# A change to a kernel

A Trainium2 kernel in Tile for eight cores. Each change is traced through the code before it is run; then its result is given, and at the end why.

## The inputs

From the reference program:

~~~python
kernel_name = 'mk_seq_preln_d1_jaxref_r4_49629d'
~~~

The reference program's inputs, by name, type and shape, before any split over the cores:

~~~text
L0_attn_x: bfloat16 [16, 512, 256]
L0_attn_wq: bfloat16 [256, 256]
L0_attn_bq: bfloat16 [256]
L0_attn_wk: bfloat16 [256, 256]
L0_attn_bk: bfloat16 [256]
L0_attn_wv: bfloat16 [256, 256]
L0_attn_bv: bfloat16 [256]
L0_attn_wbeta: bfloat16 [256, 16]
L0_attn_bbeta: bfloat16 [16]
L0_attn_wo: bfloat16 [256, 256]
L0_attn_bo: bfloat16 [256]
L0_attn_w1: bfloat16 [256, 1024]
L0_attn_b1: bfloat16 [1024]
L0_attn_w2: bfloat16 [1024, 256]
L0_attn_b2: bfloat16 [256]
L0_attn_ln1_scale: bfloat16 [256]
L0_attn_ln2_scale: bfloat16 [256]
L0_ffn_weight: bfloat16 [256, 256]
L0_ffn_disha: bfloat16 [64, 256]
~~~

## The kernel

This version passes the check below.

~~~python
import numpy as np
import ml_dtypes
import concourse.bass as bass
import concourse.tile as tile
from concourse import mybir
from concourse.kernels.custom_comms import mesh
BF = mybir.dt.bfloat16
F32 = mybir.dt.float32
I32 = mybir.dt.int32
AF = mybir.ActivationFunctionType
OP = mybir.AluOpType
AX = mybir.AxisListType
P = 128
MAGIC = float(0x5F3759DF)
LAG = 12.0
def input_shard_spec():
    return {"L0_attn_x": (("core_a", "core_b", "hbm"), None, None)}
def _consts():
    p = np.arange(P)
    c = np.zeros((P, 672), np.float32)
    c[:, 0:128] = np.eye(P)
    c[0, 128:256] = 1.0
    t = np.arange(32)
    c[:, 256:288] = (p[:, None] % 32 <= t[None, :]).astype(np.float32)
    c[:, 288:416] = (p[:, None] // 16 == p[None, :] // 16).astype(np.float32)
    tt = np.arange(16)
    c[:, 416:672] = -(tt[None, :] <= tt[:, None]).astype(np.float32).reshape(1, 256)
    f = np.zeros((P, 2), np.float32)
    f[:, 0] = (p % 32 < 16).astype(np.float32)
    f[:, 1] = (p % 32 >= 16).astype(np.float32)
    return c.astype(ml_dtypes.bfloat16), f
def kernel(tc, ins, outs):
    nc = tc.nc
    out = outs[0]
    x = ins["L0_attn_x"]
    g = {k[3:]: v for k, v in ins.items()}
    cb, cf = _consts()
    cb_d = nc.inline_tensor(cb)
    cf_d = nc.inline_tensor(cf)
    U4, H = 4, 16
    NS = U4 * H
    from contextlib import ExitStack
    with ExitStack() as es:
        W = es.enter_context(tc.tile_pool(name="w", bufs=1))
        S = es.enter_context(tc.tile_pool(name="s", bufs=2))
        S1 = es.enter_context(tc.tile_pool(name="s1", bufs=1))
        S4 = es.enter_context(tc.tile_pool(name="s4", bufs=4))
        PB = es.enter_context(tc.tile_pool(name="pb", bufs=7, space=bass.MemoryType.PSUM))
        PZ = es.enter_context(tc.tile_pool(name="pz", bufs=1, space=bass.MemoryType.PSUM))
        def bank(dt=F32):
            n = 512 if dt == F32 else 1024
            return PB.tile([P, n], dt, name="bank", tag="bank")
        xs = []
        for s in range(2):
            xt = W.tile([P, U4, 256], BF, name=f"x{s}")
            for b in range(2):
                (nc.sync if b == 0 else nc.scalar).dma_start(out=xt[:, 2 * b:2 * b + 2, :], in_=x[b, 256 * s:256 * s + 256].rearrange("(i p) d -> p i d", p=P))
            xs.append(xt)
            if s == 0:
                cst = W.tile([P, 672], BF, name="cst")
                nc.sync.dma_start(out=cst[:], in_=cb_d[:])
                wraw = W.tile([P, 2, 784], BF, name="wraw")
                lnb = W.tile([P, 14], BF, name="lnb")
                nc.scalar.dma_start(out=lnb[:, 0:2], in_=g["attn_ln1_scale"].rearrange("(k p) -> p k", p=P))
                for nm, o, n in (("attn_wq", 0, 256), ("attn_wk", 256, 256), ("attn_wv", 512, 256), ("attn_wbeta", 768, 16)):
                    nc.sync.dma_start(out=wraw[:, :, o:o + n], in_=g[nm].rearrange("(k p) n -> p k n", p=P))
        ident = cst[:, 0:128]
        onesrow = cst[:, 128:256]
        cmask = cst[:, 256:288]
        dmask = cst[:, 288:416]
        tmask = cst[:, 416:672]
        brow = W.tile([P, 528], BF, name="brow")
        brow2 = W.tile([P, 512], BF, name="brow2")
        nc.vector.memset(brow[:].bitcast(F32), 0.0)
        nc.gpsimd.memset(brow2[:], 0.0)
        for nm, o, n in (("attn_bk", 0, 256), ("attn_bv", 256, 256), ("attn_bbeta", 512, 16)):
            nc.scalar.dma_start(out=brow[0:1, o:o + n], in_=g[nm].rearrange("(o n) -> o n", o=1))
        nc.scalar.dma_start(out=lnb[:, 12:14], in_=g["attn_bq"].rearrange("(k p) -> p k", p=P))
        csf = W.tile([P, 2], F32, name="csf")
        nc.scalar.dma_start(out=csf[:], in_=cf_d[:])
        nc.scalar.dma_start(out=lnb[:, 2:4], in_=g["attn_ln2_scale"].rearrange("(k p) -> p k", p=P))
        nc.scalar.dma_start(out=lnb[:, 4:12], in_=g["attn_b1"].rearrange("(m p) -> p m", p=P))
        for nm, o in (("attn_bo", 0), ("attn_b2", 256)):
            nc.scalar.dma_start(out=brow2[0:1, o:o + 256], in_=g[nm].rearrange("(o n) -> o n", o=1))
        wo = W.tile([P, 2, 256], BF, name="wo")
        nc.sync.dma_start(out=wo[:], in_=g["attn_wo"].rearrange("(k p) n -> p k n", p=P))
        w1 = W.tile([P, 2, 1024], BF, name="w1")
        nc.sync.dma_start(out=w1[:], in_=g["attn_w1"].rearrange("(k p) n -> p k n", p=P))
        w2 = W.tile([P, 8, 256], BF, name="w2")
        nc.sync.dma_start(out=w2[:], in_=g["attn_w2"].rearrange("(k p) n -> p k n", p=P))
        wf = W.tile([P, 2, 256], BF, name="wf")
        nc.sync.dma_start(out=wf[:], in_=g["ffn_weight"].rearrange("(k p) n -> p k n", p=P))
        dsh = W.tile([P, 256], BF, name="dsh")
        nc.sync.dma_start(out=dsh[0:64, :], in_=g["ffn_disha"][:, :])
        nc.sync.dma_start(out=dsh[64:128, :], in_=g["ffn_disha"][:, :])
        lnf = W.tile([P, 14], F32, name="lnf")
        nc.vector.tensor_copy(out=lnf[:, 0:2], in_=lnb[:, 0:2])
        wqkv = W.tile([P, 2, 784], BF, name="wqkv")
        perm = lambda t_, o: t_[:, o:o + 16]
        for k in range(2):
            nc.vector.tensor_scalar(out=wqkv[:, k, 0:768], in0=wraw[:, k, 0:768], scalar1=lnf[:, k:k + 1], scalar2=None, op0=OP.mult)
            nc.vector.tensor_scalar(out=wqkv[:, k, 768:784].rearrange("p (j g q) -> p g j q", j=4, g=2), in0=wraw[:, k, 768:784].rearrange("p (g j q) -> p g j q", g=2, j=4), scalar1=lnf[:, k:k + 1], scalar2=None, op0=OP.mult)
        bbs = W.tile([P, 16], BF, name="bbs")
        nc.vector.tensor_copy(out=bbs[:].rearrange("p (j g q) -> p g j q", j=4, g=2), in_=brow[:, 512:528].rearrange("p (g j q) -> p g j q", g=2, j=4))
        nc.vector.tensor_copy(out=lnf[:, 2:14], in_=lnb[:, 2:14])
        Tbd = W.tile([P, NS, 128], BF, name="Tbd")
        Gbd = W.tile([P, NS, 128], BF, name="Gbd")
        Pbs = [W.tile([P, NS, 128], BF, name=f"Pb{s}") for s in range(2)]
        for t_ in (Gbd, Tbd, Pbs[0], Pbs[1]):
            nc.gpsimd.memset(t_[:].rearrange("p n t -> p (n t)").bitcast(F32), 0.0)
        def rsqrt(xin, n, tag, iters=2):
            y = S.tile([P, n], F32, name="rs_y" + tag)
            t = S.tile([P, n], F32, name="rs_t" + tag)
            nc.vector.tensor_scalar(out=y[:].bitcast(I32), in0=xin.bitcast(I32), scalar1=-0.5, scalar2=MAGIC, op0=OP.mult, op1=OP.add)
            for _ in range(iters):
                nc.vector.tensor_tensor(out=t[:], in0=xin, in1=y[:], op=OP.mult)
                nc.vector.scalar_tensor_tensor(out=t[:], in0=t[:], scalar=-0.5, in1=y[:], op0=OP.mult, op1=OP.mult)
                nc.vector.scalar_tensor_tensor(out=y[:], in0=t[:], scalar=1.5, in1=y[:], op0=OP.add, op1=OP.mult)
            return y
        state = {}
        pz = PZ.tile([P, 64], F32, name="pz")
        def front(s):
            mv = S.tile([P, U4, 2], F32, name="mv")
            for u in range(U4):
                st = S4.tile([P, 6], F32, name="st")
                nc.vector.bn_stats(out=st[:], in_=xs[s][:, u, :])
                nc.vector.bn_aggr(out=mv[:, u, :], in_=st[:])
            ve = S.tile([P, 2, U4], F32, name="ve")
            nc.vector.tensor_scalar(out=ve[:, 0, :], in0=mv[:, :, 1], scalar1=1e-5, scalar2=None, op0=OP.add)
            nc.vector.tensor_scalar(out=ve[:, 1, :], in0=mv[:, :, 1], scalar1=1.0 + 1e-6, scalar2=1e-11, op0=OP.mult, op1=OP.add)
            rs2 = rsqrt(ve[:].rearrange("p a u -> p (a u)"), 2 * U4, "a")
            rstd, rc = rs2[:, 0:U4], rs2[:, U4:2 * U4]
            x1 = W.tile([P, U4, 256], BF, name=f"x1_{s}")
            h = S1.tile([P, U4, 256], BF, name="h")
            for u in range(U4):
                nc.vector.tensor_scalar(out=h[:, u, :], in0=xs[s][:, u, :], scalar1=mv[:, u, 0:1], scalar2=rc[:, u:u + 1], op0=OP.subtract, op1=OP.mult)
                nc.gpsimd.tensor_scalar(out=x1[:, u, :], in0=xs[s][:, u, :], scalar1=mv[:, u, 0:1], scalar2=rstd[:, u:u + 1], op0=OP.subtract, op1=OP.mult)
            yield 1.5
            hT = S1.tile([P, 2, 512], BF, name="hT")
            for k in range(2):
                pt = bank(BF)
                for u in range(U4):
                    nc.tensor.transpose(pt[:, u * 128:(u + 1) * 128], h[:, u, k * 128:(k + 1) * 128], ident)
                nc.scalar.copy(out=hT[:, k, :], in_=pt[:, 0:512])
            yield 2
            KV = W.tile([P, U4, 2, 256], BF, name=f"KV{s}")
            ss = S.tile([P, U4, H], F32, name="ss")
            for u in range(U4):
                p1 = bank()
                for k in range(2):
                    nc.tensor.matmul(p1[:], lhsT=hT[:, k, u * 128:(u + 1) * 128], rhs=wqkv[:, k, 256:768], start=(k == 0), stop=False)
                nc.tensor.matmul(p1[:], lhsT=onesrow, rhs=brow[:, 0:512], start=False, stop=True)
                nc.scalar.copy(out=KV[:, u, :, :].rearrange("p a e -> p (a e)"), in_=p1[:])
                ksq = S.tile([P, 256], BF, name="ksq")
                nc.scalar.activation(out=ksq[:], in_=p1[:, 0:256], func=AF.Square)
                nc.vector.tensor_reduce(out=ss[:, u, :], in_=ksq[:].rearrange("p (h e) -> p h e", e=16), axis=AX.X, op=OP.add)
            yield 4
            pbt = bank()
            for u in range(U4):
                sl = slice(u * 16, u * 16 + 16)
                for k in range(2):
                    nc.tensor.matmul(pbt[:, sl], lhsT=hT[:, k, u * 128:(u + 1) * 128], rhs=wqkv[:, k, 768:784], start=(k == 0), stop=False)
                nc.tensor.matmul(pbt[:, sl], lhsT=onesrow, rhs=bbs[:], start=False, stop=True)
            bt = S.tile([P, NS], F32, name="bt")
            nc.scalar.activation(out=bt[:], in_=pbt[:, 0:64], func=AF.Tanh, scale=0.5)
            beta = S.tile([P, NS], BF, name="beta")
            nc.vector.tensor_scalar(out=beta[:], in0=bt[:], scalar1=0.5, scalar2=0.5, op0=OP.mult, op1=OP.add)
            ssf = ss[:].rearrange("p u h -> p (u h)")
            yk = rsqrt(ssf, NS, "k")
            nk = S.tile([P, U4, H], F32, name="nk")
            nkf = nk[:].rearrange("p u h -> p (u h)")
            nc.vector.tensor_tensor(out=nkf, in0=ssf, in1=yk[:], op=OP.mult)
            nc.vector.tensor_scalar(out=nkf, in0=nkf, scalar1=1e-6, scalar2=None, op0=OP.add)
            nc.vector.reciprocal(out=nkf, in_=nkf)
            for u in range(U4):
                kv_ = KV[:, u, 0, :].rearrange("p (h e) -> p h e", e=16)
                nc.vector.tensor_tensor(out=kv_, in0=kv_, in1=nk[:, u, :].unsqueeze(2).broadcast_to([P, H, 16]), op=OP.mult)
            yield 5
            KQT = W.tile([P, 2, 2, 512], BF, name=f"KQT{s}")
            KTm = S1.tile([P, 2, 2, 512], BF, name="KTm")
            for gi in range(2):
                pq = bank()
                for k in range(2):
                    nc.tensor.matmul(pq[:], lhsT=wqkv[:, k, gi * 128:(gi + 1) * 128], rhs=hT[:, k, :], start=(k == 0), stop=(k == 1))
                nc.scalar.activation(out=KQT[:, gi, 1, :], in_=pq[:], func=AF.Identity, bias=lnf[:, 12 + gi:13 + gi])
            pt = bank(BF)
            for gi in range(2):
                for u in range(U4):
                    nc.tensor.transpose(pt[:, gi * 512 + u * 128:gi * 512 + (u + 1) * 128], KV[:, u, 0, gi * 128:(gi + 1) * 128], ident)
            nc.scalar.copy(out=KQT[:, :, 0, :], in_=pt[:].rearrange("p (g n) -> p g n", g=2))
            for q in range(2):
                nc.vector.tensor_scalar(out=KTm[:, q, :, :], in0=KQT[:, :, 0, :], scalar1=csf[:, q:q + 1], scalar2=None, op0=OP.mult)
            yield 3
            Gc = S1.tile([P, NS, 32], BF, name="Gc")
            Pc = S1.tile([P, NS, 32], BF, name="Pc")
            for up in range(2):
                gb = [bank() for _ in range(4)]
                yield 0
                for u2 in range(2):
                    u = up * 2 + u2
                    for gq in range(4):
                        gi, q = gq // 2, gq % 2
                        for r in range(4):
                            tk = slice(u * 128 + 32 * r, u * 128 + 32 * r + 32)
                            for j in range(4):
                                sl = slice(32 * j, 32 * j + 32)
                                nc.tensor.matmul(gb[j][32 * r:32 * r + 32, (u2 * 4 + gq) * 64:(u2 * 4 + gq + 1) * 64].rearrange("p (a t) -> p a t", a=2),
                                                 lhsT=KTm[sl, q, gi, tk], rhs=KQT[sl, gi, :, tk], start=True, stop=True)
                for j in range(4):
                    src = gb[j][:].rearrange("p (u m a t) -> p u m a t", u=2, m=4, a=2)
                    dv = lambda t_: t_.rearrange("p (u j m) t -> p u j m t", u=4, j=4)[:, 2 * up:2 * up + 2, j, :, :]
                    nc.scalar.copy(out=dv(Gc[:]), in_=src[:, :, :, 0, :])
                    nc.vector.tensor_tensor(out=dv(Pc[:]), in0=src[:, :, :, 1, :], in1=cmask.unsqueeze(1).unsqueeze(1).broadcast_to([P, 2, 4, 32]), op=OP.mult)
            for r in range(4):
                nc.sync.dma_start(out=Pbs[s][32 * r:32 * r + 32, :, 32 * r:32 * r + 32], in_=Pc[32 * r:32 * r + 32, :, :])
            yield 6
            bl_p = bank(BF)
            for hf in range(2):
                sl = slice(64 * hf, 64 * hf + 64)
                nc.tensor.transpose(bl_p[sl, 0:64], beta[sl, :], cst[sl, 64 * hf:64 * hf + 64])
            nbl = S.tile([P, 4, 16], BF, name="nbl")
            nc.vector.tensor_scalar(out=nbl[:].rearrange("p u t -> p (u t)"), in0=bl_p[:, 0:64], scalar1=-1.0, scalar2=None, op0=OP.mult)
            BM = S1.tile([P, 16, 4, 16], BF, name="BM")
            for u in range(4):
                nc.gpsimd.tensor_tensor(out=BM[:, :, u, :], in0=tmask.rearrange("p (t j) -> p t j", t=16), in1=nbl[:, u, :].unsqueeze(1).broadcast_to([P, 16, 16]), op=OP.mult)
            AL = S1.tile([P, 16, 16, 4], BF, name="AL")
            for par in range(2):
                gl = bank(BF)
                for t in range(16):
                    for hf in range(2):
                        sl = slice(64 * hf, 64 * hf + 64)
                        nc.tensor.transpose(gl[sl, t * 64:(t + 1) * 64], Gc[sl, :, par * 16 + t], cst[sl, 64 * hf:64 * hf + 64])
                glv = gl[:].rearrange("p (t c q s) -> p c t q s", t=16, c=2, q=2)
                for c2 in range(2):
                    nc.vector.tensor_tensor(out=AL[:, :, :, c2 * 2 + par], in0=glv[:, c2, :, par, :], in1=nbl[:, c2 * 2 + par, :].unsqueeze(2).broadcast_to([P, 16, 16]), op=OP.mult)
            nc.gpsimd.memset(AL[:].rearrange("p t s u -> p (t s) u")[:, 0:256:17, :], 1.0)
            yield 5
            for t in range(1, 15):
                n = 15 - t
                tmp = S.tile([P, 56 * 4], BF, name="tmp")
                tv = tmp[:, 0:n * t * 4].rearrange("p (s j u) -> p s j u", s=n, j=t)
                nc.vector.tensor_tensor(out=tv, in0=AL[:, t + 1:16, t, :].unsqueeze(2).broadcast_to([P, n, t, 4]), in1=AL[:, t, 0:t, :].unsqueeze(1).broadcast_to([P, n, t, 4]), op=OP.mult)
                nc.vector.tensor_tensor(out=AL[:, t + 1:16, 0:t, :], in0=AL[:, t + 1:16, 0:t, :], in1=tv, op=OP.add)
            yield 8
            TL = S1.tile([P, 16, 4, 16], BF, name="TL")
            nc.vector.tensor_tensor(out=TL[:], in0=AL[:].rearrange("p t s u -> p t u s"), in1=BM[:], op=OP.mult)
            tp = bank(BF)
            for t in range(16):
                for hf in range(2):
                    sl = slice(64 * hf, 64 * hf + 64)
                    nc.tensor.transpose(tp[sl, t * 64:(t + 1) * 64], TL[sl, t, :, :].rearrange("p u s -> p (u s)"), cst[sl, 64 * hf:64 * hf + 64])
            Tc = S1.tile([P, NS, 2, 16], BF, name="Tc")
            for q in range(2):
                nc.scalar.activation(out=Tc[:, :, q, :], in_=tp[:].rearrange("p (t n) -> p n t", t=16), func=AF.Copy, scale=csf[:, q:q + 1])
            if s == 1:
                yield "X0"
            for r in range(4):
                nc.sync.dma_start(out=Gbd[32 * r:32 * r + 16, :, 32 * r + 16:32 * r + 32], in_=Gc[32 * r:32 * r + 16, :, 16:32])
            for r in range(4):
                nc.sync.dma_start(out=Tbd[32 * r:32 * r + 32, :, 32 * r:32 * r + 32], in_=Tc[32 * r:32 * r + 32, :, :, :].rearrange("p n q t -> p n (q t)"))
            yield 9
            Xf = S.tile([P, U4, 2, 256], BF, name="Xf")
            hslot = lambda hh: (hh % 8) // 2 * 4 + hh // 8 * 2 + hh % 2
            for u in range(U4):
                yield 2.5 if u else 0
                X0 = S.tile([P, 2, 256], BF, name="X0")
                B1 = S.tile([P, 2, 256], BF, name="B1")
                cv = lambda t_, hh: t_.rearrange("p (a e) -> p a e", a=2)[:, :, hh * 16:(hh + 1) * 16]
                fl = lambda t_: t_.rearrange("p a e -> p (a e)")
                pa = bank()
                for hh in range(H):
                    nc.tensor.matmul(cv(pa[:], hh), lhsT=Tbd[:, u * 16 + hslot(hh), :], rhs=KV[:, u, :, hh * 16:(hh + 1) * 16], start=True, stop=True)
                nc.scalar.mul(out=fl(X0[:]), in_=pa[:], mul=-1.0)
                pb_ = bank()
                nc.tensor.matmul(pb_[:], lhsT=ident, rhs=fl(KV[:, u, :, :]), start=True, stop=False)
                for hh in range(H):
                    nc.tensor.matmul(cv(pb_[:], hh), lhsT=Gbd[:, u * 16 + hslot(hh), :], rhs=X0[:, :, hh * 16:(hh + 1) * 16], start=False, stop=(hh == H - 1))
                nc.vector.tensor_copy(out=fl(B1[:]), in_=pb_[:])
                pc = bank()
                for hh in range(H):
                    nc.tensor.matmul(cv(pc[:], hh), lhsT=Tbd[:, u * 16 + hslot(hh), :], rhs=B1[:, :, hh * 16:(hh + 1) * 16], start=True, stop=True)
                nc.scalar.copy(out=fl(Xf[:, u, :, :]), in_=pc[:])
            done.add(f"X{s}")
            yield 10
            WTn = S.tile([P, 2, 512], BF, name="WTn")
            pt = bank(BF)
            for gi in range(2):
                for u in range(U4):
                    nc.tensor.transpose(pt[:, gi * 512 + u * 128:gi * 512 + (u + 1) * 128], Xf[:, u, 0, gi * 128:(gi + 1) * 128], ident)
            nc.scalar.mul(out=WTn[:].rearrange("p g n -> p (g n)"), in_=pt[:], mul=-1.0)
            yield 2
            Fb = S1.tile([P, 8, 4, 128], BF, name="Fb")
            Dc = S1.tile([P, 8, 4, 16], BF, name="Dc")
            for i2 in range(2):
                yield 4 if i2 else 0
                fb = [bank() for _ in range(4)]
                for bg in range(4):
                    b, gi = bg // 2, bg % 2
                    gs = slice(gi * 128, gi * 128 + 128)
                    for r in range(4):
                        qs = slice(32 * r, 32 * r + 32)
                        u = b * 2 + i2
                        nc.tensor.matmul(fb[r][:, bg * 128:(bg + 1) * 128], lhsT=Xf[qs, u, 0, gs], rhs=KV[qs, u, 0, gs], start=True, stop=True)
                for r in range(4):
                    nc.vector.scalar_tensor_tensor(out=Fb[:, i2 * 4 + r, :, :], in0=fb[r][:].rearrange("p (m n) -> p m n", m=4), scalar=-1.0, in1=dmask.unsqueeze(1).broadcast_to([P, 4, 128]), op0=OP.mult, op1=OP.mult)
                db = [bank() for _ in range(4)]
                for bg in range(4):
                    b, gi = bg // 2, bg % 2
                    u = b * 2 + i2
                    for j in range(4):
                        hs = slice(gi * 128 + 32 * j, gi * 128 + 32 * j + 32)
                        for r in range(4):
                            qs = slice(32 * r, 32 * r + 32)
                            nc.tensor.matmul(db[r][32 * j:32 * j + 32, bg * 32:(bg + 1) * 32], lhsT=KV[qs, u, 0, hs], rhs=Xf[qs, u, 1, hs], start=True, stop=True)
                for r in range(4):
                    dt_ = S.tile([P, 4, 16], F32, name="dt")
                    dv = db[r][:, 0:128].rearrange("p (m a e) -> p m a e", m=4, a=2)
                    nc.scalar.activation(out=dt_[:], in_=dv[:, :, 0, :], func=AF.Copy, scale=csf[:, 0:1])
                    nc.vector.scalar_tensor_tensor(out=Dc[:, i2 * 4 + r, :, :], in0=dv[:, :, 1, :], scalar=csf[:, 1:2], in1=dt_[:], op0=OP.mult, op1=OP.add)
            state[s] = dict(x1=x1, KV=KV, KQT=KQT, Xf=Xf, WTn=WTn, Fb=Fb, Dc=Dc)
        Zall = W.tile([P, 17, 64], BF, name="Zall")
        nc.gpsimd.memset(Zall[:, 0, :], 0.0)
        def scan(s):
            Fb, Dc = state[s]["Fb"], state[s]["Dc"]
            for cc in range(8):
                c = 8 * s + cc
                if c == 15:
                    break
                yield 0.7
                nc.tensor.matmul(pz[:], lhsT=ident, rhs=Dc[:, cc, :, :].rearrange("p m e -> p (m e)"), start=(c == 0), stop=True, skip_group_check=True)
                if c:
                    for bg in range(4):
                        nc.tensor.matmul(pz[:, bg * 16:(bg + 1) * 16], lhsT=Fb[:, cc, bg, :], rhs=Zall[:, c, bg * 16:(bg + 1) * 16], start=False, stop=True, skip_group_check=True)
                nc.vector.tensor_copy(out=Zall[:, c + 1, :], in_=pz[:])
        def attn_out(s):
            st = state[s]
            Xf, WTn, KQT, x1 = st["Xf"], st["WTn"], st["KQT"], st["x1"]
            Zw = S1.tile([P, 8, 4, 8, 16], BF, name="Zw")
            for cc in range(8):
                nc.gpsimd.tensor_tensor(out=Zw[:, cc, :, :, :], in0=Zall[:, 8 * s + cc, :].rearrange("p (m e) -> p m e", e=16).unsqueeze(2).broadcast_to([P, 4, 8, 16]),
                                        in1=dmask.rearrange("p (h e) -> p h e", e=16).unsqueeze(1).broadcast_to([P, 4, 8, 16]), op=OP.mult)
            yield 2
            ab = S1.tile([P, U4, 256], BF, name="ab")
            sa = S.tile([P, U4], F32, name="sa")
            st["ab"], st["sa"] = ab, sa
            for u in range(U4):
                b, i2 = u // 2, u % 2
                yield 2.5 if u else 0
                pu = bank()
                zs = lambda r, gi: Zw[:, i2 * 4 + r, b * 2 + gi, :, :].rearrange("p h e -> p (h e)")
                first = lambda r: s == 0 and i2 == 0 and r == 0
                nc.tensor.matmul(pu[:, 0:256], lhsT=ident, rhs=Xf[:, u, 1, :], start=True, stop=True, skip_group_check=True)
                for gi in range(2):
                    for r in range(4):
                        if not first(r):
                            nc.tensor.matmul(pu[32 * r:32 * r + 32, gi * 128:(gi + 1) * 128], lhsT=WTn[:, gi, u * 128 + 32 * r:u * 128 + 32 * r + 32], rhs=zs(r, gi), start=False, stop=True, skip_group_check=True)
                Uc = S.tile([P, 256], BF, name="Uc")
                nc.scalar.copy(out=Uc[:], in_=pu[:, 0:256])
                po = bank()
                for hh in range(H):
                    nc.tensor.matmul(po[:, hh * 16:(hh + 1) * 16], lhsT=Pbs[s][:, u * 16 + hslot_(hh), :], rhs=Uc[:, hh * 16:(hh + 1) * 16], start=(hh == 0), stop=True, skip_group_check=True)
                for gi in range(2):
                    for r in range(4):
                        if not first(r):
                            nc.tensor.matmul(po[32 * r:32 * r + 32, gi * 128:(gi + 1) * 128], lhsT=KQT[:, gi, 1, u * 128 + 32 * r:u * 128 + 32 * r + 32], rhs=zs(r, gi), start=False, stop=True, skip_group_check=True)
                ob = S.tile([P, 256], BF, name="ob")
                nc.scalar.copy(out=ob[:], in_=po[:, 0:256])
                pt = bank(BF)
                for k in range(2):
                    nc.tensor.transpose(pt[:, k * 128:(k + 1) * 128], ob[:, k * 128:(k + 1) * 128], ident)
                oT = S.tile([P, 2, 128], BF, name="oT")
                nc.vector.tensor_copy(out=oT[:].rearrange("p k t -> p (k t)"), in_=pt[:, 0:256])
                pa = bank()
                for k in range(2):
                    nc.tensor.matmul(pa[:, 0:256], lhsT=oT[:, k, :], rhs=wo[:, k, :], start=(k == 0), stop=False)
                nc.tensor.matmul(pa[:, 0:256], lhsT=ident, rhs=x1[:, u, :], start=False, stop=False)
                nc.tensor.matmul(pa[:, 0:256], lhsT=onesrow, rhs=brow2[:, 0:256], start=False, stop=True)
                nc.vector.tensor_copy(out=ab[:, u, :], in_=pa[:, 0:256])
                junk = S.tile([P, 256], BF, name="junk")
                nc.scalar.activation(out=junk[:], in_=pa[:, 0:256], func=AF.Square, accum_out=sa[:, u:u + 1])
        def back(s):
            st = state[s]
            ab, sa = st["ab"], st["sa"]
            ys = W.tile([P, U4, 256], BF, name=f"ys{s}")
            st["ys"] = ys
            nc.vector.tensor_scalar(out=sa[:], in0=sa[:], scalar1=1.0 / 256, scalar2=1e-6, op0=OP.mult, op1=OP.add)
            ra = rsqrt(sa[:], U4, "c")
            h2 = S1.tile([P, U4, 256], BF, name="h2")
            for u in range(U4):
                nc.vector.tensor_scalar(out=h2[:, u, :], in0=ab[:, u, :], scalar1=ra[:, u:u + 1], scalar2=None, op0=OP.mult)
            yield 3
            h2T = S1.tile([P, 2, 512], BF, name="h2T")
            for k in range(2):
                pt = bank(BF)
                for u in range(U4):
                    nc.tensor.transpose(pt[:, u * 128:(u + 1) * 128], h2[:, u, k * 128:(k + 1) * 128], ident)
                nc.scalar.copy(out=h2T[:, k, :], in_=pt[:, 0:512])
            gt = S1.tile([P, 8, 512], BF, name="gt")
            for m in range(8):
                yield 0.8
                pm = bank()
                for k in range(2):
                    nc.tensor.matmul(pm[:], lhsT=w1[:, k, m * 128:(m + 1) * 128], rhs=h2T[:, k, :], start=(k == 0), stop=(k == 1))
                nc.scalar.activation(out=gt[:, m, :], in_=pm[:], func=AF.Gelu_apprx_tanh, bias=lnf[:, 4 + m:5 + m])
            x2 = S1.tile([P, U4, 256], BF, name="x2")
            mv = S.tile([P, U4, 2], F32, name="mv2")
            for u in range(U4):
                yield 1
                pm = bank()
                for m in range(8):
                    nc.tensor.matmul(pm[:, 0:256], lhsT=gt[:, m, u * 128:(u + 1) * 128], rhs=w2[:, m, :], start=(m == 0), stop=False)
                nc.tensor.matmul(pm[:, 0:256], lhsT=ident, rhs=ab[:, u, :], start=False, stop=False)
                nc.tensor.matmul(pm[:, 0:256], lhsT=ident, rhs=xs[s][:, u, :], start=False, stop=False)
                nc.tensor.matmul(pm[:, 0:256], lhsT=onesrow, rhs=brow2[:, 256:512], start=False, stop=True)
                nc.scalar.copy(out=x2[:, u, :], in_=pm[:, 0:256])
                st6 = S4.tile([P, 6], F32, name="st6")
                nc.vector.bn_stats(out=st6[:], in_=pm[:, 0:256])
                nc.vector.bn_aggr(out=mv[:, u, :], in_=st6[:])
            v2 = S.tile([P, U4], F32, name="v2")
            nc.vector.tensor_scalar(out=v2[:], in0=mv[:, :, 1], scalar1=1e-5, scalar2=None, op0=OP.add)
            rs = rsqrt(v2[:], U4, "d")
            h3 = S1.tile([P, U4, 256], BF, name="h3")
            for u in range(U4):
                nc.vector.tensor_scalar(out=h3[:, u, :], in0=x2[:, u, :], scalar1=mv[:, u, 0:1], scalar2=rs[:, u:u + 1], op0=OP.subtract, op1=OP.mult)
            yield 3
            h3T = S1.tile([P, 2, 512], BF, name="h3T")
            for k in range(2):
                pt = bank(BF)
                for u in range(U4):
                    nc.tensor.transpose(pt[:, u * 128:(u + 1) * 128], h3[:, u, k * 128:(k + 1) * 128], ident)
                nc.vector.tensor_copy(out=h3T[:, k, :], in_=pt[:, 0:512])
            for u in range(U4):
                yield 0.8
                pf = bank()
                for k in range(2):
                    nc.tensor.matmul(pf[:, 0:256], lhsT=h3T[:, k, u * 128:(u + 1) * 128], rhs=wts["weff"][:, k, :], start=(k == 0), stop=False)
                nc.tensor.matmul(pf[:, 0:256], lhsT=ident, rhs=x2[:, u, :], start=False, stop=True)
                nc.scalar.copy(out=ys[:, u, :], in_=pf[:, 0:256])
        def gather(s, ys):
            every = (Pbs[0] if s == 0 else Tbd)[:].rearrange("p n t -> p (n t)").rearrange("p (r f) -> p r f", r=8)
            mesh.tile_mesh_allgather_device(tc, every, ys[:].rearrange("p u d -> p (u d)"), "R p f -> S p R f", replica_groups=[list(range(8))], stream=f"g{s}")
            for r in range(8):
                for b in range(2):
                    nc.sync.dma_start(out=out[2 * r + b, 256 * s:256 * s + 256].rearrange("(i p) d -> p i d", p=P), in_=every[:, r, b * 512:b * 512 + 512].rearrange("p (i d) -> p i d", i=2))
        hslot_ = lambda hh: (hh % 8) // 2 * 4 + hh // 8 * 2 + hh % 2
        wts = {}
        done = set()
        def weight_prep():
            for k in range(2):
                nc.vector.tensor_scalar(out=w1[:, k, :], in0=w1[:, k, :], scalar1=lnf[:, 2 + k:3 + k], scalar2=None, op0=OP.mult)
            wts["weff"] = weff = W.tile([P, 2, 256], BF, name="weff")
            pw = bank(BF)
            for ko in range(2):
                for kd in range(2):
                    nc.tensor.transpose(pw[:, kd * 256 + ko * 128:kd * 256 + ko * 128 + 128], wf[:, ko, kd * 128:(kd + 1) * 128], ident)
            nc.vector.tensor_tensor(out=weff[:], in0=pw[:, 0:512].rearrange("p (k n) -> p k n", k=2), in1=dsh[:].unsqueeze(1).broadcast_to([P, 2, 256]), op=OP.add)
        def stream(s):
            yield from front(s)
            if s == 1:
                yield "scan0"
            yield from scan(s)
            done.add(f"scan{s}")
            yield from attn_out(s)
            if s == 0:
                weight_prep()
            yield from back(s)
            gather(s, state[s]["ys"])
        clock = [0.0, LAG]
        live = [stream(0), stream(1)]
        need = [None, None]
        while any(live):
            k = min((k for k in range(2) if live[k] and (need[k] is None or need[k] in done)), key=lambda k: clock[k])
            if need[k] is not None:
                clock[k], need[k] = max(clock), None
            try:
                v = next(live[k])
                if isinstance(v, str):
                    need[k] = v
                else:
                    clock[k] += v
            except StopIteration:
                live[k] = None
~~~

## The check

Each version is built for the chip and then run in the instruction-level simulator with its race detector on. The run must end, and the outputs must be finite and agree with the reference within bounds. A version can fail by a data race, a semaphore race, a deadlock, NaN or inf, wrong values, a read of memory that it has not written, or a refusal by the build. The simulator fills memory that was never written with NaN and refuses most reads of bytes that still belong to an earlier tile. Tile gives a tile its slot at its first write; tiles of one tag take their slots in the order in which the code first writes them, while other ready work may be reordered; a deadlock over slots is found when the kernel is built. The race detector takes semaphore waits and drains, with what follows from them, as order. Queue order serves between TensorE's matmuls and transposes, except in the row-tile case below; on another engine it does not order a compute instruction's write after an earlier compute instruction's read, whatever the distance. It also counts as data races, when nothing orders them, two engines on one PSUM bank and 32-partition quadrant, reads included; two matmuls from different row tiles of one tiling mode into one bank and quadrant; and two Pool instructions in which different Q7 cores both read or both write the same 16 partitions, the cores being counted from each operand's start partition. A wait on an engine's compute instruction covers its earlier compute instructions. Most reads of SBUF or PSUM bytes last written under another tensor's name are refused, padding included.

## Change 1, to the kernel above

~~~diff
--- before.py
+++ after.py
@@ -38,6 +38,7 @@
     cb_d = nc.inline_tensor(cb)
     cf_d = nc.inline_tensor(cf)
     U4, H = 4, 16
+    UO = (0, 2, 1, 3)
     NS = U4 * H
     from contextlib import ExitStack
     with ExitStack() as es:
@@ -50,6 +51,9 @@
         def bank(dt=F32):
             n = 512 if dt == F32 else 1024
             return PB.tile([P, n], dt, name="bank", tag="bank")
+        warm = W.tile([P, 1], F32, name="warm")
+        nc.vector.memset(warm[:], 0.0)
+        nc.scalar.activation(out=warm[:], in_=warm[:], func=AF.Gelu_apprx_tanh)
         xs = []
         for s in range(2):
             xt = W.tile([P, U4, 256], BF, name=f"x{s}")
@@ -241,7 +245,7 @@
                 tv = tmp[:, 0:n * t * 4].rearrange("p (s j u) -> p s j u", s=n, j=t)
                 nc.vector.tensor_tensor(out=tv, in0=AL[:, t + 1:16, t, :].unsqueeze(2).broadcast_to([P, n, t, 4]), in1=AL[:, t, 0:t, :].unsqueeze(1).broadcast_to([P, n, t, 4]), op=OP.mult)
                 nc.vector.tensor_tensor(out=AL[:, t + 1:16, 0:t, :], in0=AL[:, t + 1:16, 0:t, :], in1=tv, op=OP.add)
-            yield 8
+            yield 9
             TL = S1.tile([P, 16, 4, 16], BF, name="TL")
             nc.vector.tensor_tensor(out=TL[:], in0=AL[:].rearrange("p t s u -> p t u s"), in1=BM[:], op=OP.mult)
             tp = bank(BF)
@@ -256,32 +260,28 @@
                 yield "X0"
             for r in range(4):
                 nc.sync.dma_start(out=Gbd[32 * r:32 * r + 16, :, 32 * r + 16:32 * r + 32], in_=Gc[32 * r:32 * r + 16, :, 16:32])
-            for r in range(4):
-                nc.sync.dma_start(out=Tbd[32 * r:32 * r + 32, :, 32 * r:32 * r + 32], in_=Tc[32 * r:32 * r + 32, :, :, :].rearrange("p n q t -> p n (q t)"))
-            yield 9
+            for r, eng in ((2, nc.scalar.copy), (0, nc.vector.tensor_copy), (3, nc.gpsimd.tensor_copy), (1, nc.vector.tensor_copy)):
+                eng(out=Tbd[32 * r:32 * r + 32, :, 32 * r:32 * r + 32], in_=Tc[32 * r:32 * r + 32, :, :, :].rearrange("p n q t -> p n (q t)"))
+            yield 3
             Xf = S.tile([P, U4, 2, 256], BF, name="Xf")
             hslot = lambda hh: (hh % 8) // 2 * 4 + hh // 8 * 2 + hh % 2
-            for u in range(U4):
-                yield 2.5 if u else 0
-                X0 = S.tile([P, 2, 256], BF, name="X0")
-                B1 = S.tile([P, 2, 256], BF, name="B1")
-                cv = lambda t_, hh: t_.rearrange("p (a e) -> p a e", a=2)[:, :, hh * 16:(hh + 1) * 16]
-                fl = lambda t_: t_.rearrange("p a e -> p (a e)")
-                pa = bank()
-                for hh in range(H):
-                    nc.tensor.matmul(cv(pa[:], hh), lhsT=Tbd[:, u * 16 + hslot(hh), :], rhs=KV[:, u, :, hh * 16:(hh + 1) * 16], start=True, stop=True)
-                nc.scalar.mul(out=fl(X0[:]), in_=pa[:], mul=-1.0)
-                pb_ = bank()
-                nc.tensor.matmul(pb_[:], lhsT=ident, rhs=fl(KV[:, u, :, :]), start=True, stop=False)
-                for hh in range(H):
-                    nc.tensor.matmul(cv(pb_[:], hh), lhsT=Gbd[:, u * 16 + hslot(hh), :], rhs=X0[:, :, hh * 16:(hh + 1) * 16], start=False, stop=(hh == H - 1))
-                nc.vector.tensor_copy(out=fl(B1[:]), in_=pb_[:])
-                pc = bank()
-                for hh in range(H):
-                    nc.tensor.matmul(cv(pc[:], hh), lhsT=Tbd[:, u * 16 + hslot(hh), :], rhs=B1[:, :, hh * 16:(hh + 1) * 16], start=True, stop=True)
-                nc.scalar.copy(out=fl(Xf[:, u, :, :]), in_=pc[:])
+            cv = lambda t_, hh: t_.rearrange("p (a e) -> p a e", a=2)[:, :, hh * 16:(hh + 1) * 16]
+            fl = lambda t_: t_.rearrange("p a e -> p (a e)")
+            XB = S1.tile([P, 2, U4, 2, 256], BF, name="XB", tag="gt")
+            X0, B1 = XB[:, 0], XB[:, 1]
+            def apply(M, src, evac):
+                for u in UO:
+                    pa = bank()
+                    for hh in range(H):
+                        nc.tensor.matmul(cv(pa[:], hh), lhsT=M[:, u * 16 + hslot(hh), :], rhs=src[:, u, :, hh * 16:(hh + 1) * 16], start=True, stop=True)
+                    evac(u, pa)
+            apply(Tbd, KV, lambda u, pa: nc.scalar.mul(out=fl(X0[:, u]), in_=pa[:], mul=-1.0))
+            yield 2
+            apply(Gbd, X0, lambda u, pa: nc.vector.tensor_tensor(out=fl(B1[:, u]), in0=pa[:], in1=fl(KV[:, u]), op=OP.add))
+            yield 2
+            apply(Tbd, B1, lambda u, pa: nc.scalar.copy(out=fl(Xf[:, u]), in_=pa[:]))
             done.add(f"X{s}")
-            yield 10
+            yield 3
             WTn = S.tile([P, 2, 512], BF, name="WTn")
             pt = bank(BF)
             for gi in range(2):
@@ -292,7 +292,7 @@
             Fb = S1.tile([P, 8, 4, 128], BF, name="Fb")
             Dc = S1.tile([P, 8, 4, 16], BF, name="Dc")
             for i2 in range(2):
-                yield 4 if i2 else 0
+                yield 3 if i2 else 0
                 fb = [bank() for _ in range(4)]
                 for bg in range(4):
                     b, gi = bg // 2, bg % 2
@@ -320,64 +320,85 @@
             state[s] = dict(x1=x1, KV=KV, KQT=KQT, Xf=Xf, WTn=WTn, Fb=Fb, Dc=Dc)
         Zall = W.tile([P, 17, 64], BF, name="Zall")
         nc.gpsimd.memset(Zall[:, 0, :], 0.0)
+        def widen(s, cc):
+            Zw = state[s]["Zw"]
+            eng = nc.vector if cc % 2 == 0 else nc.gpsimd
+            eng.tensor_tensor(out=Zw[:, cc, :, :, :], in0=Zall[:, 8 * s + cc, :].rearrange("p (m e) -> p m e", e=16).unsqueeze(2).broadcast_to([P, 4, 8, 16]),
+                              in1=dmask.rearrange("p (h e) -> p h e", e=16).unsqueeze(1).broadcast_to([P, 4, 8, 16]), op=OP.mult)
         def scan(s):
             Fb, Dc = state[s]["Fb"], state[s]["Dc"]
+            state[s]["Zw"] = S1.tile([P, 8, 4, 8, 16], BF, name="Zw")
             for cc in range(8):
                 c = 8 * s + cc
-                if c == 15:
-                    break
+                if c < 15:
+                    nc.tensor.matmul(pz[:], lhsT=ident, rhs=Dc[:, cc, :, :].rearrange("p m e -> p (m e)"), start=(c == 0), stop=True, skip_group_check=True)
+                    if c:
+                        for bg in range(4):
+                            nc.tensor.matmul(pz[:, bg * 16:(bg + 1) * 16], lhsT=Fb[:, cc, bg, :], rhs=Zall[:, c, bg * 16:(bg + 1) * 16], start=False, stop=True, skip_group_check=True)
+                    nc.vector.tensor_copy(out=Zall[:, c + 1, :], in_=pz[:])
+                if c:
+                    widen(s, cc)
                 yield 0.7
-                nc.tensor.matmul(pz[:], lhsT=ident, rhs=Dc[:, cc, :, :].rearrange("p m e -> p (m e)"), start=(c == 0), stop=True, skip_group_check=True)
-                if c:
-                    for bg in range(4):
-                        nc.tensor.matmul(pz[:, bg * 16:(bg + 1) * 16], lhsT=Fb[:, cc, bg, :], rhs=Zall[:, c, bg * 16:(bg + 1) * 16], start=False, stop=True, skip_group_check=True)
-                nc.vector.tensor_copy(out=Zall[:, c + 1, :], in_=pz[:])
         def attn_out(s):
             st = state[s]
-            Xf, WTn, KQT, x1 = st["Xf"], st["WTn"], st["KQT"], st["x1"]
-            Zw = S1.tile([P, 8, 4, 8, 16], BF, name="Zw")
-            for cc in range(8):
-                nc.gpsimd.tensor_tensor(out=Zw[:, cc, :, :, :], in0=Zall[:, 8 * s + cc, :].rearrange("p (m e) -> p m e", e=16).unsqueeze(2).broadcast_to([P, 4, 8, 16]),
-                                        in1=dmask.rearrange("p (h e) -> p h e", e=16).unsqueeze(1).broadcast_to([P, 4, 8, 16]), op=OP.mult)
-            yield 2
+            Xf, WTn, KQT, x1, Zw = st["Xf"], st["WTn"], st["KQT"], st["x1"], st["Zw"]
             ab = S1.tile([P, U4, 256], BF, name="ab")
             sa = S.tile([P, U4], F32, name="sa")
             st["ab"], st["sa"] = ab, sa
-            for u in range(U4):
-                b, i2 = u // 2, u % 2
-                yield 2.5 if u else 0
+            Uc = S1.tile([P, U4, 256], BF, name="Uc")
+            ob = S1.tile([P, U4, 256], BF, name="ob")
+            oT = S1.tile([P, 2, U4, 128], BF, name="oT")
+            pair = lambda t_: t_.rearrange("p (b e) -> p b e", b=2)
+            uv = lambda t_, i2: t_.rearrange("p (b i) e -> p b i e", b=2)[:, :, i2, :]
+            for i2 in range(2):
                 pu = bank()
-                zs = lambda r, gi: Zw[:, i2 * 4 + r, b * 2 + gi, :, :].rearrange("p h e -> p (h e)")
+                zs = lambda r, b, gi: Zw[:, i2 * 4 + r, b * 2 + gi, :, :].rearrange("p h e -> p (h e)")
                 first = lambda r: s == 0 and i2 == 0 and r == 0
-                nc.tensor.matmul(pu[:, 0:256], lhsT=ident, rhs=Xf[:, u, 1, :], start=True, stop=True, skip_group_check=True)
-                for gi in range(2):
-                    for r in range(4):
-                        if not first(r):
-                            nc.tensor.matmul(pu[32 * r:32 * r + 32, gi * 128:(gi + 1) * 128], lhsT=WTn[:, gi, u * 128 + 32 * r:u * 128 + 32 * r + 32], rhs=zs(r, gi), start=False, stop=True, skip_group_check=True)
-                Uc = S.tile([P, 256], BF, name="Uc")
-                nc.scalar.copy(out=Uc[:], in_=pu[:, 0:256])
+                for b in range(2):
+                    u, o = b * 2 + i2, b * 256
+                    nc.tensor.matmul(pu[:, o:o + 256], lhsT=ident, rhs=Xf[:, u, 1, :], start=(b == 0), stop=True, skip_group_check=True)
+                for b in range(2):
+                    u, o = b * 2 + i2, b * 256
+                    for gi in range(2):
+                        for r in range(4):
+                            if not first(r):
+                                nc.tensor.matmul(pu[32 * r:32 * r + 32, o + gi * 128:o + (gi + 1) * 128], lhsT=WTn[:, gi, u * 128 + 32 * r:u * 128 + 32 * r + 32], rhs=zs(r, b, gi), start=False, stop=True, skip_group_check=True)
+                nc.scalar.copy(out=uv(Uc[:], i2), in_=pair(pu[:]))
+                yield 1.5
                 po = bank()
-                for hh in range(H):
-                    nc.tensor.matmul(po[:, hh * 16:(hh + 1) * 16], lhsT=Pbs[s][:, u * 16 + hslot_(hh), :], rhs=Uc[:, hh * 16:(hh + 1) * 16], start=(hh == 0), stop=True, skip_group_check=True)
-                for gi in range(2):
-                    for r in range(4):
-                        if not first(r):
-                            nc.tensor.matmul(po[32 * r:32 * r + 32, gi * 128:(gi + 1) * 128], lhsT=KQT[:, gi, 1, u * 128 + 32 * r:u * 128 + 32 * r + 32], rhs=zs(r, gi), start=False, stop=True, skip_group_check=True)
-                ob = S.tile([P, 256], BF, name="ob")
-                nc.scalar.copy(out=ob[:], in_=po[:, 0:256])
+                for b in range(2):
+                    u, o = b * 2 + i2, b * 256
+                    for gi in range(2):
+                        for r in range(4):
+                            if not first(r):
+                                nc.tensor.matmul(po[32 * r:32 * r + 32, o + gi * 128:o + (gi + 1) * 128], lhsT=KQT[:, gi, 1, u * 128 + 32 * r:u * 128 + 32 * r + 32], rhs=zs(r, b, gi), start=(b == 0 and gi == 0), stop=True, skip_group_check=True)
+                for b in range(2):
+                    u, o = b * 2 + i2, b * 256
+                    for hh in range(H):
+                        nc.tensor.matmul(po[:, o + hh * 16:o + (hh + 1) * 16], lhsT=Pbs[s][:, u * 16 + hslot_(hh), :], rhs=Uc[:, u, hh * 16:(hh + 1) * 16], start=False, stop=True, skip_group_check=True)
+                nc.vector.tensor_copy(out=uv(ob[:], i2), in_=pair(po[:]))
+                yield 1.5
                 pt = bank(BF)
+                for b in range(2):
+                    u = b * 2 + i2
+                    for k in range(2):
+                        nc.tensor.transpose(pt[:, (k * 2 + b) * 128:(k * 2 + b + 1) * 128], ob[:, u, k * 128:(k + 1) * 128], ident)
                 for k in range(2):
-                    nc.tensor.transpose(pt[:, k * 128:(k + 1) * 128], ob[:, k * 128:(k + 1) * 128], ident)
-                oT = S.tile([P, 2, 128], BF, name="oT")
-                nc.vector.tensor_copy(out=oT[:].rearrange("p k t -> p (k t)"), in_=pt[:, 0:256])
+                    (nc.scalar.copy if k else nc.vector.tensor_copy)(out=uv(oT[:, k], i2), in_=pair(pt[:, k * 256:(k + 1) * 256]))
+                yield 1
                 pa = bank()
-                for k in range(2):
-                    nc.tensor.matmul(pa[:, 0:256], lhsT=oT[:, k, :], rhs=wo[:, k, :], start=(k == 0), stop=False)
-                nc.tensor.matmul(pa[:, 0:256], lhsT=ident, rhs=x1[:, u, :], start=False, stop=False)
-                nc.tensor.matmul(pa[:, 0:256], lhsT=onesrow, rhs=brow2[:, 0:256], start=False, stop=True)
-                nc.vector.tensor_copy(out=ab[:, u, :], in_=pa[:, 0:256])
-                junk = S.tile([P, 256], BF, name="junk")
-                nc.scalar.activation(out=junk[:], in_=pa[:, 0:256], func=AF.Square, accum_out=sa[:, u:u + 1])
+                for b in range(2):
+                    u, o = b * 2 + i2, b * 256
+                    for k in range(2):
+                        nc.tensor.matmul(pa[:, o:o + 256], lhsT=oT[:, k, u, :], rhs=wo[:, k, :], start=(k == 0), stop=False)
+                    nc.tensor.matmul(pa[:, o:o + 256], lhsT=ident, rhs=x1[:, u, :], start=False, stop=False)
+                    nc.tensor.matmul(pa[:, o:o + 256], lhsT=onesrow, rhs=brow2[:, 0:256], start=False, stop=True)
+                for b in range(2):
+                    u, o = b * 2 + i2, b * 256
+                    junk = S.tile([P, 256], BF, name="junk")
+                    nc.scalar.activation(out=junk[:], in_=pa[:, o:o + 256], func=AF.Square, accum_out=sa[:, u:u + 1])
+                nc.vector.tensor_copy(out=uv(ab[:], i2), in_=pair(pa[:]))
+                yield 1
         def back(s):
             st = state[s]
             ab, sa = st["ab"], st["sa"]
~~~

### Trace

1. Hunks in order.
 - `UO` fixes a loop order.
 - `warm` is a [128,1] tile, memset by VectorE and passed through Gelu on ScalarE.
 - `yield 8` becomes 9.
 - The four Tbd DMAs become engine copies: r=2 ScalarE, r=0 and r=1 VectorE, r=3 Pool.
 - The per-u X0/B1 chain becomes three `apply` passes over `XB` (S1, tag "gt"), and the identity matmul becomes a VectorE add of KV.
 - Some yields change.
 - `Zw` moves into `scan`, with `widen` split between VectorE and Pool.
 - `attn_out` pairs two u values in one bank (pu, po, pt, pa), with Uc, ob and oT now in S1 tiles.

2. `warm`. The memset writes all 128x1 values before the activation reads them in place, and Tile orders the two through that tile. Gelu of 0 is finite. Closed.

3. `XB` under tag "gt". XB is 2·4·2·256·2 = 8192 bytes per partition, and `gt` is 8·512·2 = 8192 bytes, so the slot does not grow. First writes by the clocks: XB of s=0 at 35.5+3 = 38.5, XB of s=1 at 53.5, gt of s=0 in back(0) later, and gt of s=1 last. Does XB of s=1 wait on something behind it? It needs XB of s=0 released, whose last reader is the third apply at 42.5, already coded. gt of s=0 needs the s=1 third apply, coded at 57.5, before back(0). No cycle.

4. The apply arithmetic. The old bank held KV + G·X0, and the new one adds KV on VectorE, with one PSUM input and one SBUF input. Each matmul has start=True on its own columns. Clearing bits does not clear data, and nothing accumulates later in that bank. The result is the same.

5. `Zw` and `widen`. For s=0, cc=0 is never widened, because `if c:` skips it. The reader is `zs(r,b,gi)` at index i2*4+r, and index 0 is skipped by `first`. For s=1, cc=0 gives c=8, which is widened from Zall[:,8], written by scan 0. At c=15 the pz step is skipped and Zall[:,15] was written at c=14. All reads are covered.

6. `pu` pairing. start=(b==0) on the full 128-partition matmul clears all bits of the bank. The b=1 identity matmul finds clear bits and overwrites, and the WTn matmuls then add. Correct.

7. `po` pairing. The starts are now on the KQT matmuls: `start=(b == 0 and gi == 0)`, under `if not first(r)`. For s=0, i2=0, r=0 is skipped for both b, so partitions 0-31 of that bank receive no start. The Pbs matmuls follow with start=False on all 128 partitions. The Trainium skill's PSUM page says first_mm clears only the quadrants it writes, and a matmul without it adds where the bit is set. The starts of r=1..3 leave quadrant 0 alone. What did the earlier tile leave there? The clocks give: s=1 second apply at 55.5 (4 banks), pu of s=0 at 56.1, s=1 third apply at 57.5 (4 banks), po at 57.6. If the seven slots are taken in turn, the tile seven earlier is the u=1 bank of the Gbd pass. Its last matmul (hh=15) cleared the bank and set columns 240-255 and 496-511. Head 15 of rows 0-31 would therefore add onto foreign data, nonzero in rows 16-31. This is a real fault: wrong numbers, or a refused read of an earlier tile, late in the run.

8. `pt`, `oT`, `pa`. pt fills 512 bf16 columns in order (k,b), and `uv(oT[:, k], i2)` takes u = b*2+i2. In pa, start at b=1 clears the bits of the finished b=0 group, but that group gets no further matmul, so its data stays. The Square and the copy both read pa on two engines; Tile serializes same-bank pairs of two engines. Closed.

9. The Tbd copies. The partitions match (32r to 32r), and the output (q t) size 32 matches. Zero memsets of Tbd precede, tracked by tile. The destination now depends on engines rather than a DMA. The Pool copy for r=3 starts at partition 96. The check counts Q7 cores from each operand's start partition, so partitions 96-111 are served here by core 0 and 112-127 by core 1. In a full-height Pool instruction the same partitions are served by cores 6 and 7.

10. Which full-height Pool instructions can neighbour it? At s=0 the copy is coded at clock 35.5. Stream 1 at 33.5 has coded four `nc.gpsimd.tensor_tensor(out=BM...)` and the AL memset. BM and AL have one slot each, so their s=1 tiles wait for the s=0 TL multiply on VectorE. The s=0 copy waits on Tc, which follows tp and the same TL multiply. Both therefore become ready after TL, on the same queue.

11. Is there an order between them? The copy's waits reach Tc on ScalarE, tp on TensorE, TL on VectorE, and through TL the s=0 BM and AL memset on Pool. That closes the s=0 Pool instructions. It does not reach the s=1 BM instructions: Tc of s=0 does not need them, and their consumer is the s=1 TL, coded at 47.5. In the other order, s=1 BM waits on nbl, tmask and the release of the s=0 BM, none of which follows the s=0 copy. BM and Tbd share no bytes, so Tile has no byte dependency between the two to place a wait for.

12. Does Pool queue order help? The Trainium skill's GPSIMD page states that consecutive Pool instructions are no barrier between Q7 cores; a core starts the next instruction when its own share is done. So core 0 can write Tbd[96:112] while core 6 still writes BM[96:112]. Both write the same 16 partitions from different cores, which the check counts as a data race. The passing version had no Pool compute starting off partition 0, since these blocks moved by DMA.

13. Weighing. The riskiest new access is the Pool copy at partition 96, unordered against stream 1's BM work. It arises early, near clock 35, and depends on missing order rather than values. The missing start in po is met later, near 57.6, and would show as wrong values or a refused read. The forecast is a data race first, with wrong values as the runner-up.

Verdict before the run: it fails with a data race (chance of passing: 6 in 100).

### Result

The version read memory that it had not written, or went out of bounds.

~~~text
concourse.bass_interp.WorkerFailure: Worker process crashed during simulation: 1 (exit code 1), 2 (exit code 1), 3 (exit code 1), 4 (exit code 1), 5 (exit code 1), 6 (exit code 1), 7 (exit code 1), 8 (exit code 1)
Worker 1 raised RuntimeError: Attempt to read data for psum tensor bank_2096 (id: 88) accessed memory that's potentially conflicting with
- bank_2008 (line 53, id: 83)
(The other workers' errors are in this exception's `raised`, and on stderr.)
~~~

## Trying a fix

Step 7 found it: `po` gets no start in rows 0-31. Counting names, bank_2096 (id 88) is likely that `po`, and bank_2008 (id 83) the preceding `pu`, since 1 + 15 + 4·18 = 88 lies between them. Supplying the r=0 start keeps the KQT-first order.

~~~diff
--- before.py
+++ after.py
@@ -337,6 +337,5 @@
                             nc.tensor.matmul(pz[:, bg * 16:(bg + 1) * 16], lhsT=Fb[:, cc, bg, :], rhs=Zall[:, c, bg * 16:(bg + 1) * 16], start=False, stop=True, skip_group_check=True)
                     nc.vector.tensor_copy(out=Zall[:, c + 1, :], in_=pz[:])
-                if c:
-                    widen(s, cc)
+                widen(s, cc)
                 yield 0.7
         def attn_out(s):
@@ -371,6 +370,5 @@
                     for gi in range(2):
                         for r in range(4):
-                            if not first(r):
-                                nc.tensor.matmul(po[32 * r:32 * r + 32, o + gi * 128:o + (gi + 1) * 128], lhsT=KQT[:, gi, 1, u * 128 + 32 * r:u * 128 + 32 * r + 32], rhs=zs(r, b, gi), start=(b == 0 and gi == 0), stop=True, skip_group_check=True)
+                            nc.tensor.matmul(po[32 * r:32 * r + 32, o + gi * 128:o + (gi + 1) * 128], lhsT=KQT[:, gi, 1, u * 128 + 32 * r:u * 128 + 32 * r + 32], rhs=zs(r, b, gi), start=(b == 0 and gi == 0), stop=True, skip_group_check=True)
                 for b in range(2):
                     u, o = b * 2 + i2, b * 256
~~~

The r=0 matmul now opens rows 0-31 with a start, so all four quadrants of `po` are cleared before `Pbs` adds. Its operand is zero: `Zall[:, 0, :]` is memset and now widened into `Zw[:, 0]` on VectorE, with no new tile. The values stay the same. The larger risk is the second fault of steps 9 to 12, the Pool copy at partition 96, which the crash may have hidden; it weighs heavily. Chance of passing: 30 in 100.

The patched version passed the check.

The run confirms that `po` lacked a start in rows 0-31; the patched version was not run on a chip. The patch cures the fault and keeps the change's order. It gives up the skip of r=0 in `po`: four more matmuls, by zero, and one more `widen`. `pu` needs no mending, since its first start covers all partitions. The forecast's "the second fault of steps 9 to 12" is false: those Pool lines are unchanged and the detector reported nothing.

## Why change 1 failed

By the Trainium skill's PSUM page, a start clears written-bits only in the quadrants its matmul writes, and a matmul without it adds where a bit is set. Before the change, the `hh == 0` matmul of `Pbs` opened `po` with a start over all 128 partitions, so skipping r=0 among the later KQT matmuls was harmless. A chip would be harmed too: it adds stale sums wherever bits are set, without an error.

The trace in hindsight. Step 7 found the cause, including "a refused read of an earlier tile", but step 13 ranked a race above it.

Steps 11 and 12 concluded that `nc.gpsimd.tensor_copy` for r=3 has no order against stream 1's `BM` work. As step 10 says, `BM` has one slot and its s=0 tile is last read by the s=0 `TL` multiply. Tiles take slots at first write, so s=1 `BM` writes follow that read, and step 11 is right that this alone does not order them against the copy. The failing run stopped at the refused read. The patched version leaves those lines alone and passed with the race detector on, so the race that steps 12 and 13 forecast was not in the program as built. Step 11's list of waits did not settle the matter; which order covers the two is not printed.

Step 7's predecessor tile and columns rest on slots taken in turn. The count in the try points to a nearer predecessor, likely `pu`, whose full-height matmuls set the bits of all 512 columns. The foreign data would then reach every head's columns in rows 0-31, not only head 15. Step 13 mentioned a refused read but named only wrong values as the runner-up, although the check refuses a read of an earlier tile's bytes.

To carry over. When the start flag moves from a full-height matmul to per-quadrant ones, list for every loop trip, skipped ones included, which quadrants receive a start before any accumulating write.
